# A change to a kernel

A Trainium2 kernel in raw Bass. Each change is traced through the code before it is run; then its result is given, and at the end why.

## The inputs

From the reference program:

~~~python
kernel_name = 'mk_gnn_preln_d4_gnn_r32_5a5eee'
~~~

The reference program's inputs, by name, type and shape:

~~~text
x: float32 [50000, 128]
src: int32 [50000]
dst: int32 [50000]
edge_weight: float32 [50000]
L0_gnn_W1: float32 [128, 128]
L0_gnn_b1: float32 [128]
L0_gnn_W2: float32 [128, 128]
L0_gnn_b2: float32 [128]
L1_gnn_W: float32 [128, 256]
L1_gnn_b: float32 [128]
L2_gnn_W_self1: float32 [128, 256]
L2_gnn_W_neigh1: float32 [128, 256]
L2_gnn_b1: float32 [256]
L2_gnn_W_self2: float32 [256, 128]
L2_gnn_W_neigh2: float32 [256, 128]
L2_gnn_b2: float32 [128]
L3_gnn_We1: float32 [257, 128]
L3_gnn_be1: float32 [128]
L3_gnn_We2: float32 [128, 128]
L3_gnn_be2: float32 [128]
L3_gnn_Wu1: float32 [256, 128]
L3_gnn_bu1: float32 [128]
L3_gnn_Wu2: float32 [128, 128]
L3_gnn_bu2: float32 [128]
L3_gnn_gamma: float32 [128]
L3_gnn_beta: float32 [128]
~~~

## The kernel

This version passes the check below. Parts that the changes do not touch are left out, as marked.

~~~python
from contextlib import ExitStack
import concourse.bass as bass
from concourse import mybir
F32 = mybir.dt.float32
F16 = mybir.dt.float16
I32 = mybir.dt.int32
ALU = mybir.AluOpType
ACT = mybir.ActivationFunctionType
ds = bass.ds
P = 128
NODES = 50000
EDGES = 50000
BLOCKS = 392
TILES = 392
NP = BLOCKS * P
PAD_NODE = NP - 1
FULL = NODES // P
REST = NODES - FULL * P
# ... lines 19 to 22 left out
CH = 4
# ... lines 24 to 26 left out
Q4 = 4
BC = BLOCKS // Q4
GROUPS = BLOCKS // Q4
TURNS = GROUPS // 2
RING = 32
GC = 4
AGR = 52
W4 = Q4 * P
# ... lines 35 to 37 left out
class Chain:
    def __init__(self, eng, sem):
        self.eng, self.sem, self.done, self.i, self.k, self.per = eng, sem, 0, None, 0, 0
# ... lines 41 to 46 left out
    def mark(self, ins):
        ins.then_inc(self.sem, 1)
        if self.i is None:
            self.done += 1
            return self.done
        self.k += 1
        return self.i, self.per, self.done - self.first * self.per + self.k
# ... lines 54 to 57 left out
    def after(self, mark):
        if not isinstance(mark, int):
            mark = mark[0] * mark[1] + mark[2]
        self.eng.wait_ge(self.sem, mark)
    def link(self, ins):
        self.after(self.mark(ins))
def staggered(eng, parts, chain=None, links=0):
    most = max(lag for lag, _ in parts)
    first = max(1, (most + 3) // 2)
    first += (TURNS - first) % 2
    for n in range(2 * first):
        for lag, do in parts:
            if n >= lag:
                do(*divmod(n - lag, 2))
    with eng.Fori(first, TURNS - 1, 2) as i:
        if chain:
            chain.turn(i, 2 * links, first)
        for b in range(4):
            for lag, do in parts:
                back, parity = divmod(b - lag, 2)
                do(i + back, parity)
        if chain:
            chain.over(TURNS)
    for n in range(GROUPS, GROUPS + most):
        for lag, do in parts:
            if n - lag < GROUPS:
                do(*divmod(n - lag, 2))
def program(nc, a, out):
    with ExitStack() as ctx, ExitStack() as early:
        def sb(name, shape, dt=F32):
            return ctx.enter_context(nc.sbuf_tensor(name, shape, dt))
        def tmp(name, shape, dt=F32):
            return early.enter_context(nc.sbuf_tensor(name, shape, dt))
        def sem(name):
            return ctx.enter_context(nc.semaphore(name))
        def pair(name):
            return [sem(f"{name}{k}") for k in range(2)]
# ... lines 95 to 108 left out
        def q(t):
            return t.rearrange("p (j d) -> p j d", j=Q4)
# ... lines 111 to 123 left out
        w1 = sb("w1", [P, P]); w2 = sb("w2", [P, P]); wlT = sb("wlT", [P, 2, P])
        w31 = sb("w31", [P, 2, 2 * P])
        ws1, wn1 = w31[:, 0, :], w31[:, 1, :]
        w42 = sb("w42", [P, 2, 2, P])
        we1 = sb("we1", [P, 2, P])
        wu1 = sb("wu1", [P, 2, P]); wu2 = sb("wu2", [P, P])
        b1col = sb("b1col", [P, 2]); bu1col = sb("bu1col", [P, 1])
        b1bc = sb("b1bc", [P, P]); we1c = sb("we1c", [P, P])
# ... lines 132 to 138 stand in the diff
        iota_i = tmp("iota_i", [P, STEPS], I32); iota_h = tmp("iota_h", [P, BLOCKS], F16)
        upper = tmp("upper", [P, P]); upper_h = tmp("upper_h", [P, P], F16)
        lower_h = tmp("lower_h", [P, P], F16); ones_h = tmp("ones_h", [P, P], F16)
        part_i = tmp("part_i", [P, 1], I32); part_f = tmp("part_f", [P, 1])
        cut_i = tmp("cut_i", [P, TILES], I32)
# ... lines 144 to 152 stand in the diff
        cnt = tmp("cnt", [BC, Q4]); cntk = tmp("cntk", [BC, Q4]); big = tmp("big", [BC, 1])
        pair_in = tmp("pair_in", [BC, Q4, 2]); rho = tmp("rho", [BC, Q4]); before = tmp("before", [BC, Q4])
        before_i = tmp("before_i", [BC, Q4], I32); first = tmp("first", [BC, Q4]); start = tmp("start", [BC, Q4])
        diag = tmp("diag", [BC, Q4, BC]); blk = tmp("blk", [BC, Q4])
        tri = tmp("tri", [BC, BLOCKS]); prec = tmp("prec", [BC, Q4, BLOCKS]); perm = tmp("perm", [BC, Q4, BLOCKS])
# ... lines 158 to 169 left out
        pack = [tmp(f"pack{k}", [P, CH, 4], I32) for k in range(2)]
        e_in = tmp("e_in", [BC, Q4, P * 4], I32); e_f = tmp("e_f", [BC, P]); e_dst = tmp("e_dst", [BC, Q4, P])
        sel = tmp("sel", [BC, 2, STEPS])
        wl = tmp("wl", [P, 2 * P]); we2 = tmp("we2", [P, P]); we2T = tmp("we2T", [P, P]); be2col = tmp("be2col", [P, 1])
# ... lines 174 to 180 stand in the diff
        H = sb("H", [P, 2, 2, W4])
        ES = sb("ES", [P, 2, W4])
        RB = [w42[0:1, :, :, :].rearrange("p h k d -> p (h k d)"), w31[0:1, :, :].rearrange("p h d -> p (h d)")]
        banks = ctx.enter_context(nc.psum_tensor("banks", [P, 8 * W4], F32))
# ... lines 185 to 193 stand in the diff
        s_dg = sem("degree_rank_order"); s_dgt = sem("degree_rows"); s_dgc = sem("degree_rows_read"); s_dr = sem("degree_rows_stored")
        s_tabm = sem("table_products"); s_tabr = sem("table_reads"); s_ge = sem("table_masks")
        s_diag = sem("diag_made"); s_base = sem("rank_bases"); s_rk = sem("rank_onehots")
        s_rank = sem("rank_products"); s_rr = sem("rank_reads"); s_pack = pair("rows_packed")
        s_scat = pair("rows_placed"); s_el = sem("sorted_loaded"); s_ec = sem("sorted_cast")
        s_et = sem("sorted_turned"); s_er = sem("sorted_read"); s_sel = sem("tile_masks"); s_selm = sem("tile_products")
        s_rel = sem("walk_ready"); s_wt = sem("weights_turned"); s_ezero = sem("message_tail_zeroed"); s_tq = sem("message_steps_stored"); s_steps = sem("message_steps_loaded")
        tiles_ready = sem("tiles_ready"); win_done = sem("windows_done"); oh_ready = sem("onehots_ready")
        ev_act = sem("sums_copied"); ev_first = sem("first_sums_copied")
        chunk_in = [sem(f"chunk_gathered{k}") for k in range(RING // GC)]
        idx_own = sem("indices_copied")
        paced = sem("paced")
        link_v = sem("vector_link")
        s_var = sem("variances_made"); s_sd = sem("deviations_made"); s_pre = sem("rows_prepared"); s_ho = sem("rows_normed"); s_tr = sem("rows_turned"); s_ht = sem("turned_copied")
        s_mm = sem("products_made"); s_t1 = sem("table_copied"); s_t2 = sem("state_added")
        s_mma = sem("hidden_products"); s_hid = sem("hidden_made"); s_fin = sem("output_made")
        s_row = sem("rows_scaled")
        s_es = sem("edges_summed"); s_gl = sem("messages_made")
# ... lines 212 to 221 stand in the diff
        def turns(d, w, i=0):
            return i * TURN[w][min(d, 6)] + TURNS * sum(TURN[w][:d])
        def need(eng, s, value):
            if not isinstance(value, int) or value > 0:
                eng.wait_ge(s, value)
        def settled(eng, d):
            for what, sems in (("st", st), ("sv", sv), ("sh", sh)):
                for k in range(2):
                    need(eng, sems[k], turns(d + 1, what))
        why = "counts of edges and blocks bound every entry"
        def entries(eng, table, n, most):
            return [nc.s_assert_within(v, 0, most, skip_runtime_bounds_check_because=why) for v in
                    nc.values_load_multi_w_load_instructions(table, engines=[eng.engine], min_val=0, max_val=most,
                                                             skip_runtime_bounds_check_because=why)[1]]
# ... lines 236 to 241 stand in the diff
        def half_of(d, b, k):
            if d == 4:
                return [ps[7 - 3 * h].rearrange("p (j k d) -> p j k d", j=2, k=2)[:, :, k, :] for h in range(2)]
            return [banks[:, 5 * W4:7 * W4].rearrange("p (j k d) -> p j k d", j=Q4, k=2)[:, :, k, :]]
# ... lines 246 to 248 left out
        def stand(eng):
            eng.sem_inc(paced, 1)
        @block.sync
        def _(sp):
# ... lines 253 to 255 left out
            for t, name in ((src_o, "src"), (dst_o, "dst"), (ew_o, "edge_weight")):
                sp.dma_start(t[0:whole, :], a[name][0:whole * full].rearrange("(p c) -> p c", c=full)).then_inc(s_load, 16)
                sp.dma_start(t[whole:whole + 1, 0:EDGES - whole * full],
                             a[name][whole * full:EDGES].rearrange("(p c) -> p c", p=1)).then_inc(s_load, 16)
# ... lines 260 to 279 left out
            for dst_, src_ in loads:
                sp.dma_start(dst_, src_, allow_slow_non_contiguous=True).then_inc(s_w, 16)
            sp.wait_ge(s_const, 3)
            sp.dma_start(e_d[TILES * P:(TILES + US) * P].rearrange("(t p) d -> p t d", p=P),
# ... lines 284 to 312 stand in the diff
                g = 2 * i + b
                for j, r in enumerate(spots(g)):
                    if isinstance(g, int) and g == GROUPS - 1 and j >= 2:
                        part = slice((j - 2) * (REST // 2), (j - 1) * (REST // 2))
                        sp.dma_start(q(x_rank[g])[part, 2, :], rest(2)[part]).then_inc(sx[b], 16)
                        continue
                    r = nc.s_assert_within(r, 0, (FULL - 1) * P, skip_runtime_bounds_check_because="the last two ranks are the last two blocks")
                    sp.dma_start(q(x_rank[g])[:, j, :], a["x"][ds(r, P), :]).then_inc(sx[b], 16)
            staggered(sp, [(1, store0), (1, by_rank)])
            for k in range(2):
                sp.wait_ge(s_scat[k], 16 * TILES // 2)
# ... lines 324 to 328 left out
            sp.sem_inc(s_tq, 1)
            def placed(d, table, buf, ready, done):
                def do(i, b):
                    g = 2 * i + b
                    sp.wait_ge(ready[0], g + (at(d, ready[1]) + 1))
                    stand(sp)
                    for j, r in enumerate(spots(g)):
                        sp.dma_start(table[ds(r, P), :], q(buf[:, b, :])[:, j, :]).then_inc(done[b], 16)
                return do
            def whole_rows(d, table, buf, ready, done):
                def do(i, b):
                    g = 2 * i + b
                    sp.wait_ge(ready[0], g + (at(d, ready[1]) + 1))
                    stand(sp)
                    sp.dma_start(table[g], Z4(i, b) if buf is H else buf[:, b, :]).then_inc(done[b], 16)
                return do
            def loaded(d, table, buf, free, done):
                def do(i, b):
                    g = 2 * i + b
                    need(sp, free[0], g + (at(d, free[1]) - 1))
                    stand(sp)
                    sp.dma_start(buf[:, b, :] if len(buf.shape) == 3 else buf[:, b, 0, :], table[g]).then_inc(done[b], 16)
                return do
            def kept(d, what, sems):
                for k in range(2):
                    sp.wait_ge(sems[k], turns(d + 1, what))
            staggered(sp, [(0, placed(1, tabs[1], T1, (s_t1, "t1"), st))])
            for k in range(2):
                sp.wait_ge(sx[k], 64 * TURNS)
            def load2(i, b):
# ... lines 359 to 361 left out
                sp.dma_start(XB[:, b, 0:2 * P], x_rank[g][:, 0:2 * P]).then_inc(in_[b], 16)
                if isinstance(g, int) and g == GROUPS - 1:
                    sp.dma_start(q(XB[:, b, :])[0:REST, 2, :], rest(2)).then_inc(in_[b], 16)
                    return
                sp.dma_start(XB[:, b, 2 * P:4 * P], x_rank[g][:, 2 * P:4 * P]).then_inc(in_[b], 16)
# ... lines 367 to 370 left out
            def placed5(i, b):
# ... lines 372 to 376 left out
                for j, r in enumerate(spots(g)):
                    sp.dma_start(pairs.rearrange("(n k) d -> n k d", k=2)[ds(r, P), :, :], T12[:, b, :, j * P:(j + 1) * P]).then_inc(st[b], 16)
# ... lines 379 to 396 left out
            def load_edges(i, b):
                w = 2 * i + b
                for k in range(2):
                    if isinstance(w, int):
                        sp.wait_ge(est[k], 16 * min((w + 5 - k) // 2, TURNS))
# ... lines 402 to 407 left out
                sp.dma_start(M[:, (2 + b) * US:(3 + b) * US, :], e_d[ds(t0, US * P), :].rearrange("(t p) d -> p t d", p=P)).then_inc(etl[b], 16)
# ... lines 409 to 434 left out
        def _(pool):
# ... lines 436 to 441 left out
            nc.gpsimd.iota(iota_i[:], [[1, STEPS]], base=0, channel_multiplier=0).then_inc(s_const, 1)
            nc.gpsimd.iota(part_i[:], [[1, 1]], base=0, channel_multiplier=1).then_inc(s_const, 1)
            pool.wait_ge(s_const, 4)
            nc.gpsimd.affine_select(out=ident[:], in_=zero[:], compare_op=ALU.not_equal, fill=1.0, base=0,
                                    pattern=[[-1, P]], channel_multiplier=1).then_inc(s_const, 1)
            nc.gpsimd.affine_select(out=upper[:], in_=zero[:], compare_op=ALU.is_ge, fill=1.0, base=0,
                                    pattern=[[-1, P]], channel_multiplier=1).then_inc(s_const, 1)
            pool.wait_ge(s_const, 6)
            nc.gpsimd.affine_select(out=dmat[:], in_=ident[:], compare_op=ALU.not_equal, fill=-1.0, base=1,
                                    pattern=[[-1, P]], channel_multiplier=1).then_inc(s_const, 1)
            pool.wait_ge(s_const, 7)
            nc.gpsimd.affine_select(out=dmat[:], in_=dmat[:], compare_op=ALU.not_equal, fill=1.0, base=1 - P,
                                    pattern=[[-1, P]], channel_multiplier=1).then_inc(s_const, 1)
            with pool.Fori(0, CHUNKS // 2) as i:
                for b in range(2):
                    pool.wait_ge(s_pack[b], i + 1)
                    stand(pool)
                    for j in range(CH):
                        nc.gpsimd.indirect_dma_start(
                            out=edges, out_offset=bass.IndirectOffsetOnAxis(ap=pos_i[b][:, j:j + 1], axis=0),
                            in_=pack[b][:, j, :], in_offset=None).then_inc(s_scat[b], 16)
# ... lines 463 to 466 left out
            def lists(turn, h, both):
                col = turn * (16 * GC) + h * (8 * GC)
# ... lines 469 to 473 left out
            def phase(ph, table):
                for k in range(2):
                    pool.wait_ge(st[k], turns(ph + 1, "st"))
                edge = ph == 5
                per = 2 if edge else RING // GC
                def arrived(c, turn):
# ... lines 480 to 486 left out
                    pool.sem_inc(tiles_ready, GC)
                def chunk(turn, c, free, between=None):
# ... lines 489 to 492 left out
                    if free is not None:
                        pool.wait_ge(*free)
# ... lines 495 to 535 left out
                phase(ph, pairs if ph == 5 else tabs[ph % 2])
        @block.scalar
        def _(act):
            def copy(dst_, src_):
                return nc.scalar.activation(dst_, src_, ACT.Copy)
# ... lines 541 to 559 stand in the diff
                    last.then_inc(s_ho, 1)
                return do
            def deviations(d, free):
                def do(i, b):
                    g = 2 * i + b
                    act.wait_ge(s_var, g + (at(d, "var") + 1))
                    need(act, free[0], g + free[1] - 1)
                    stand(act)
                    nc.scalar.activation(SD[:, b, :], MV[:, b, :, 1], ACT.Sqrt, bias=epsc[:, 0:1]).then_inc(s_sd, 1)
                return do
            def turned(d):
                def do(i, b):
                    g = 2 * i + b
                    act.wait_ge(s_tr, g + (at(d, "tr") + 1))
                    if d in (4, 6):
                        need(act, s_mma, g + (at(d, "mma") - 1))
                    elif d != 3:
                        need(act, s_mm, g + (at(d, "mm") - 1))
                    if d in (3, 5):
                        need(act, sh[b], turns(d, "sh", i))
                    stand(act)
                    copy(HT[:, b, :], ps[3] if d == 0 else pt).then_inc(s_ht, 1)
                return do
            def turned_stored(d, table):
                def do(i, b):
                    g = 2 * i + b
                    act.wait_ge(s_ht, g + (at(d, "ht") + 1))
                    stand(act)
                    act.dma_start(table[g], HT[:, b, :]).then_inc(sh[b], 16)
                return do
            def product(d):
                def do(i, b):
                    g = 2 * i + b
                    act.wait_ge(s_mm, g + (at(d, "mm") + 1))
                    need(act, st[b], turns(d, "st", i))
                    stand(act)
                    from_ = [q(ps[6 + b] if d == 0 else ps[5 + b])] if d < 2 else half_of(d, b, 0)
                    for part, bank in zip(parts_of(d, T1[:, b, :]), from_):
                        last = copy(part, bank)
                    last.then_inc(s_t1, 1)
                return do
            def sums(ph):
                def do(i, b):
                    w = 2 * i + b
                    spot = entries(act, tab_a[0:1, ds(w, 1), :].rearrange("o w k -> o (w k)"), 4, AGR * W4)
                    spot[0:2] = [nc.s_assert_within(x, 0, 3 * W4, skip_runtime_bounds_check_because=why) for x in spot[0:2]]
                    act.wait_ge(win_done, w + (WINS * ph + 1))
                    used = "var" if ph + 1 in (2, 3, 5) else "pre"
                    need(act, s_var if used == "var" else s_pre, w + (at(ph + 1, used) - 2))
                    need(act, ev_act, w + WINS * ph)
                    stand(act)
                    copy(AG[:, ds(spot[2], W4)], banks[:, ds(spot[0], W4)]).then_inc(ev_first, 1)
                    copy(AG[:, ds(spot[3], W4)], banks[:, ds(spot[1], W4)]).then_inc(ev_act, 1)
# ... lines 613 to 619 stand in the diff
                    nc.scalar.activation(sg_lo[:, c, :], iota_f[:, 0:P], ACT.Sign, bias=slo[:, ds(col, 1)])
                    nc.scalar.activation(sg_hi[:, c, :], iota_f[:, 0:BLOCKS], ACT.Sign, bias=shi[:, ds(col, 1)]).then_inc(s_sg, 1)
            act.wait_ge(s_sb, 1)
# ... lines 623 to 644 stand in the diff
            staggered(act, [(0, sums(0)), (2, turned(1)), (1, normed(1, Z)), (3, product(1))])
            settled(act, 1)
            staggered(act, [(4, normed(2, None)), (1, sums(1)), (4, turned(2)), (5, product(2)), (3, deviations(2, (s_pre, at(2, "pre"))))])
            settled(act, 2)
            staggered(act, [(1, sums(2)), (3, deviations(3, (s_pre, at(3, "pre")))), (5, turned(3)), (3, normed(3, None)), (5, turned_stored(3, h3_d))])
            def hidden4(i, b):
# ... lines 651 to 655 left out
                nc.scalar.activation(H[:, b, 1, :], ps[6], ACT.Relu, bias=b1col[:, 1:2]).then_inc(s_hid, 1)
# ... lines 657 to 665 left out
            def hidden6(i, b):
# ... lines 667 to 670 left out
                nc.scalar.activation(H[:, b, 1, :], ps[5], ACT.Gelu, bias=bu1col[:, 0:1]).then_inc(s_hid, 1)
            def copied6(i, b):
# ... lines 673 to 677 left out
                copy(T1[:, b, :], held(i, b)).then_inc(s_pre, 1)
# ... lines 679 to 681 left out
        def _(pe):
            mm = nc.tensor.matmul
            pe.wait_ge(s_cv, 4)
            pe.wait_ge(s_w, 16 * (NLOADS - 1))
            for h in range(2):
                nc.tensor.transpose(ps[6][:, h * P:(h + 1) * P], wl[:, h * P:(h + 1) * P], ident[:, :])
            nc.tensor.transpose(ps[6][:, 2 * P:3 * P], we2[:, :], ident[:, :]).then_inc(s_wt, 1)
# ... lines 689 to 703 stand in the diff
            mm(ps[5][:, 0:BLOCKS], dmat[:, :], steps_c[:, :], start=True, stop=True).then_inc(s_df, 1)
            pe.wait_ge(s_deg, 2)
            for k in range(Q4):
                last = mm(ps[2][0:BC, k:k + 1], deg[:, k * BC:(k + 1) * BC], ones[:, 0:1], start=True, stop=True)
# ... lines 708 to 740 left out
            def ranked(i, b):
                g = 2 * i + b
                for k in range(CH):
                    c = b * CH + k
                    bank = ps[4 + c % 2][:, 0:BLOCKS]
                    pe.wait_ge(s_rk, g * CH + (k + 1))
                    pe.wait_ge(s_rr, g * CH + (k + 1))
                    mm(bank, ones_h[:, :], oh_bk[:, (c - 1) % (2 * CH), :], start=False, stop=False, skip_group_check=True)
                    mm(bank, lower_h[:, :], oh_bk[:, (c - 2) % (2 * CH), :], start=False, stop=False, skip_group_check=True)
                    mm(bank, upper_h[:, :], oh_bk[:, c, :], start=False, stop=False, skip_group_check=True).then_inc(s_rank, 1)
            def turn_rows(d, src_):
                def do(i, b):
                    g = 2 * i + b
                    if d in (4, 6):
                        pe.wait_ge(s_pre, g + (at(d, "pre") + 1))
                    else:
                        pe.wait_ge(s_ho, g + (at(d, "ho") + 1))
                    need(pe, s_ht, g + at(d, "ht"))
                    if d == 4:
                        need(pe, s_t1, g + (at(4, "t1") - 2))
                        need(pe, s_t2, g + (at(4, "t2") - 2))
                    for j in range(Q4):
                        last = nc.tensor.transpose(q(ps[3] if d == 0 else pt)[:, j, :], q(src_[:, b, :])[:, j, :], ident[:, :])
                    last.then_inc(s_tr, 1)
                return do
            def products(d, w):
                def do(i, b):
                    g = 2 * i + b
                    pe.wait_ge(s_ht, g + (at(d, "ht") + 1))
                    need(pe, s_t1, g + at(d, "t1") - (1 if d < 2 else 0))
                    if d in (2, 5):
                        need(pe, s_t2, g + at(d, "t2"))
                    for j in range(Q4):
                        lhs = q(HT[:, b, :])[:, j, :]
                        if d < 2:
                            last = mm(q(ps[6 + b] if d == 0 else ps[5 + b])[:, j, :], lhs, w, start=True, stop=True)
                        else:
                            half = ps[5 + j // 2][:, (j % 2) * 2 * P:(j % 2 + 1) * 2 * P]
# ... lines 779 to 785 stand in the diff
                w = TABW[kind]
                if kind >= 2:
                    pe.wait_ge(s_tabr, kind - 1)
                for c in range(Q4):
                    pe.wait_ge(s_ge, n + 1)
                    n += 1
                    mm(ps[6 + kind % 2][:, 0:w], ones[0:BC, :], ge[:, 0:w], start=(c == 0), stop=(c == Q4 - 1)).then_inc(s_tabm, 1)
# ... lines 793 to 807 left out
            def walk(ph):
# ... lines 809 to 815 left out
                def do(i, b):
# ... lines 817 to 826 left out
                    if ph < 5:
                        pe.wait_ge(tiles_ready, ((v[15] >> 16) & 511) + (TILES * ph + 1))
# ... lines 829 to 843 left out
            def hidden4(i, b):
                g = 2 * i + b
                pe.wait_ge(s_ht, g + (at(4, "ht") + 1))
                pe.wait_ge(in_[b], turns(4, "in", i) + 16)
# ... lines 848 to 852 left out
            def out4(i, b):
                g = 2 * i + b
                pe.wait_ge(s_hid, g + (at(4, "hid") + 1))
                pe.wait_ge(s_ht, g + (at(4, "ht") + 3) if not isinstance(g, int) else at(4, "ht") + min(g + 3, GROUPS))
# ... lines 857 to 865 left out
            def hidden6(i, b):
                g = 2 * i + b
                pe.wait_ge(s_ht, g + (at(6, "ht") + 1))
                pe.wait_ge(in_[b], turns(6, "in", i) + 32)
# ... lines 870 to 875 left out
                mm(ps[5], cm[:, :], RB[b], start=False, stop=True).then_inc(s_mma, 1)
# ... lines 877 to 883 left out
        @block.vector
        def _(dve):
            v = nc.vector
            chain = Chain(dve, link_v)
# ... lines 888 to 895 stand in the diff
            v.tensor_copy(part_f[:], part_i[:])
            v.tensor_copy(upper_h[:], upper[:])
            v.tensor_copy(ones_h[:], ones[:])
            link(v.memset(zero_h[:], 0.0))
# ... lines 900 to 905 stand in the diff
                link(v.tensor_scalar(cut_i[:], t[:], 7, None, ALU.logical_shift_right))
                link(v.tensor_copy(hi[:, 0:TILES], cut_i[:]))
            v.tensor_scalar(slo[:], slo[:], -1.0, 0.5, ALU.mult, ALU.add)
            link(v.tensor_scalar(shi[:], shi[:], -1.0, 0.5, ALU.mult, ALU.add))
            dve.sem_inc(s_sb, 1)
            dve.wait_ge(s_w, 16 * (NLOADS - 1))
            dve.sem_inc(s_cv, 1)
# ... lines 913 to 920 left out
            def spread(d, b, src_, into=None):
                for j in range(Q4):
                    last = v.bn_stats(ST[:, b, j, :], q(src_)[:, j, :])
                link(last)
                stand(dve)
                for j in range(Q4):
                    last = v.bn_aggr(MV[:, b, j, :] if into is None else into[j], ST[:, b, j, :])
                return last
            def hist(i, b):
                g = 2 * i + b
                for c in range(CH):
                    col = g * CH + c
# ... lines 933 to 944 stand in the diff
            v.memset(sg_hi, 0.0)
            dve.wait_ge(s_deg, 2)
            for k in range(Q4):
                v.tensor_scalar(blk[:, k:k + 1], part_f[0:BC, :], float(k * BC), None, ALU.add)
            link(v.tensor_scalar(big[:, :], part_f[0:BC, :], float((Q4 - 1) * BC + 1 - FULL), 0.0, ALU.add, ALU.max))
            link(v.tensor_scalar(big[:, :], big[:, :], float(1 << 20), None, ALU.mult))
            dve.wait_ge(s_df, 1)
# ... lines 952 to 958 stand in the diff
            link(v.tensor_copy(cnt[:, :], ps[2][0:BC, 0:Q4]))
            v.tensor_copy(cntk[:, 0:Q4 - 1], cnt[:, 0:Q4 - 1])
            v.tensor_tensor(cntk[:, Q4 - 1:Q4], cnt[:, Q4 - 1:Q4], big[:, :], ALU.add)
            v.memset(pair_in[:, :, 0], 1.0)
# ... lines 963 to 975 left out
            dve.sem_inc(s_pr, 1)
# ... lines 977 to 995 left out
            v.tensor_copy(degr[:, :], ps[0][:, 0:BLOCKS]).then_inc(s_dg, 1)
            dve.wait_ge(s_dg, 1)
            v.tensor_scalar(ndr[:, :], degr[:, :], 1.0, None, ALU.max).then_inc(s_clamp, 1)
# ... lines 999 to 1001 left out
            v.tensor_copy(dgT[:, :], ps[3][0:BC, :]).then_inc(s_dgc, 1)
            def rank_onehot(col, c):
                v.tensor_scalar(oh_bk[:, c % (2 * CH), :], iota_h[:, :], dhi[:, ds(col, 1)], None, ALU.is_equal).then_inc(s_rk, 1)
            dve.wait_ge(s_base, 1)
# ... lines 1006 to 1033 stand in the diff
                for c in range(Q4):
                    if n:
                        dve.wait_ge(s_tabm, n)
                    n += 1
                    col = (first if kind == 2 else start)[:, c:c + 1]
                    v.tensor_scalar(ge[:, 0:TABW[kind]], iota_f[0:BC, lo:lo + TABW[kind]], col, None, ALU.is_ge).then_inc(s_ge, 1)
# ... lines 1040 to 1043 left out
                else:
                    ins = v.scalar_tensor_tensor(ls_row[:, :], got[0:1, 0:TILES], -1.0, iota_f[0:1, 0:TILES], ALU.add, ALU.add)
                link(ins)
                dve.sem_inc(s_tabr, 1)
# ... lines 1048 to 1087 left out
            for n in range(3 * Q4):
# ... lines 1089 to 1100 left out
                if k == 1:
                    v.tensor_scalar(dstT[:, part], got, 2.0, 1.0, ALU.mult, ALU.add).then_inc(s_er, 1)
                else:
                    v.tensor_copy((srcT, dstT, ewT)[k][:, part], got).then_inc(s_er, 1)
            for c in range(Q4):
                if c:
                    dve.wait_ge(s_selm, 2 * c - 1)
                v.tensor_scalar(sel[:, 0, :], t_bc[:, :], blk[:, c:c + 1], None, ALU.is_equal).then_inc(s_sel, 1)
                if c:
                    dve.wait_ge(s_selm, 2 * c)
                v.tensor_scalar(sel[:, 1, :], b_row[0:BC, :], rho[:, c:c + 1], None, ALU.is_equal).then_inc(s_sel, 1)
# ... lines 1112 to 1116 left out
            dve.sem_inc(s_rel, 1)
# ... lines 1118 to 1122 left out
            def onehots(ph):
                def do(i, b):
                    w = 2 * i + b
                    need(dve, win_done, w + (WINS * ph - 1))
                    lanes = (lanes_p if ph in (0, 1, 2, 4) else lane[:, :]).rearrange("p (o d) -> p o d", o=1).broadcast_to([P, US, P])
                    ids = dstrel[:, ds(w * US, US)].rearrange("p (s o) -> p s o", o=1).broadcast_to([P, US, P])
                    v.tensor_tensor(OH[:, b * US:(b + 1) * US, :], lanes, ids, ALU.is_equal).then_inc(oh_ready, 1)
# ... lines 1130 to 1148 left out
            def walked(d, col, bias):
                marks = {}
                def roots(i, b):
# ... lines 1152 to 1172 left out
                def stats(i, b):
# ... lines 1174 to 1185 left out
            def added(d, other, done, what):
                def do(i, b):
                    g = 2 * i + b
                    dve.wait_ge(s_t1, g + (at(d, "t1") + 1))
                    need(dve, done[b], turns(d, what, i))
                    for part, bank, more in zip(parts_of(d, T2[:, b, :]), half_of(d, b, 1), other(i, b)):
                        last = v.tensor_tensor(part, bank, more, ALU.add)
                    last.then_inc(s_t2, 1)
                return do
            settled(dve, 1)
            roots, offsets, biased, summed_rows, stats, variances = walked(2, ndr, b2_p)
# ... lines 1197 to 1199 left out
            roots, offsets, biased, summed_rows, stats, variances = walked(3, rdr, lb_p)
# ... lines 1201 to 1214 left out
            roots, offsets, biased, summed_rows, stats, variances = walked(5, rdr, None)
# ... lines 1216 to 1267 left out
~~~

## The check

Each version is built for the chip and then run in the instruction-level simulator with its race detector on. The run must end, and the outputs must be finite and agree with the reference within bounds. A version can fail by a data race, a semaphore race, a deadlock, NaN or inf, wrong values, a read of memory that it has not written, or a refusal by the build. The simulator fills memory that was never written with NaN and refuses most reads of bytes that still belong to an earlier tile.

## Change 1, to the kernel above

~~~diff
--- before.py
+++ after.py
@@ -132,7 +132,7 @@
         wm = sb("wm", [P, P]); cm = sb("cm", [1, P])
         b2bc = sb("b2bc", [P, P]); gam = sb("gam", [P, P]); bet = sb("bet", [P, P]); lbbc = sb("lbbc", [P, P])
         sb2bc = sb("sb2bc", [P, P]); be1bc = sb("be1bc", [P, P]); bu2bc = sb("bu2bc", [P, P])
-        XB = sb("XB", [P, 2, W4]); Z = sb("Z", [P, 2, W4]); HO = sb("HO", [P, 2, W4]); HT = sb("HT", [P, 2, W4])
+        XZ = sb("XZ", [P, 4, W4]); XB = XZ[:, 0:2, :]; Z = XZ[:, 2:4, :]; HO = sb("HO", [P, 2, W4]); HT = sb("HT", [P, 2, W4])
         T12 = sb("T12", [P, 2, 2, W4]); T1 = T12[:, :, 0, :]; T2 = T12[:, :, 1, :]; src2T = sb("src2T", [P, TILES], I32)
         MV = sb("MV", [P, 2, Q4, 2]); ST = sb("ST", [P, 2, Q4, 6]); SC = sb("SC", [P, 2, Q4]); BI = sb("BI", [P, 2, Q4]); SD = sb("SD", [P, 2, Q4]); epsc = sb("epsc", [P, 1])
         src_o = tmp("src_o", [P, TILES], I32); dst_o = tmp("dst_o", [P, TILES], I32); ew_o = tmp("ew_o", [P, TILES])
@@ -144,9 +144,8 @@
         slo = tmp("slo", [P, TILES]); shi = tmp("shi", [P, TILES])
         dlo = tmp("dlo", [P, TILES]); dhi = tmp("dhi", [P, TILES + 1])
         oh_lo = tmp("oh_lo", [P, 4, P], F16); oh_hi = tmp("oh_hi", [P, 4, BLOCKS], F16)
-        sg_lo = tmp("sg_lo", [P, 4, P], F16)
+        sg_lo = tmp("sg_lo", [P, 4, P], F16); edge4 = tmp("edge4", [P, TILES, 4], I32)
         steps_c = tmp("steps_c", [P, BLOCKS]); steps_d2 = tmp("steps_d2", [P, BLOCKS]); dmat = tmp("dmat", [P, P])
-        mvx = tmp("mvx", [P, BLOCKS, 2])
         oh_bk = tmp("oh_bk", [P, 2 * CH, BLOCKS], F16)
         junk = tmp("junk", [P, 2, BLOCKS])
         deg = tmp("deg", [P, BLOCKS]); dego = tmp("dego", [P, BLOCKS]); degr = tmp("degr", [P, BLOCKS]); dclamp = tmp("dclamp", [P, BLOCKS])
@@ -174,7 +173,6 @@
         ones = tmp("ones", [P, P]); zero = tmp("zero", [P, P])
         iota_f = tmp("iota_f", [P, STEPS]); nsrc = tmp("nsrc", [P, BLOCKS]); tab_q = tmp("tab_q", [1, WINS, STEPW], I32)
         sg_hi = oh_bk[:, CH:2 * CH, :]
-        sdx, scx, bix = steps_d2, steps_c, dclamp
         early.close()
         AG = sb("AG", [P, (AGR + 1) * W4])
         M = sb("M", [P, RING, P]); OH = sb("OH", [P, 2 * US, P])
@@ -185,9 +183,9 @@
         ps = [banks[:, k * W4:(k + 1) * W4] for k in range(8)]
         pt = ps[4]
         lanes_p, b1_p, b2_p, lb_p = (ps[7][:, k * P:(k + 1) * P] for k in range(4))
-        s_clamp = sem("degrees_clamped"); s_pow = sem("roots_made"); s_norm = sem("norms_made"); s_sb = sem("sign_biases_made"); s_sg = sem("signs_made"); s_df = sem("steps_differenced"); s_const = sem("consts_made"); s_cv = sem("consts_cast"); s_load = sem("edges_loaded")
+        s_clamp = sem("degrees_clamped"); s_pow = sem("roots_made"); s_sb = sem("sign_biases_made"); s_sg = sem("signs_made"); s_df = sem("steps_differenced"); s_const = sem("consts_made"); s_cv = sem("consts_cast"); s_load = sem("edges_loaded")
         s_pad = sem("padding_set"); s_w = sem("weights_loaded")
-        s_oh = sem("hist_onehots"); s_hist = sem("hist_columns")
+        s_oh = sem("hist_onehots"); s_so = sem("source_onehots"); s_hist = sem("hist_columns")
         s_deg = sem("degrees_read"); s_cnt = sem("block_counts")
         s_cd = sem("count_diag"); s_cr = sem("count_rows"); s_pr = sem("precedence"); s_ro = sem("rank_sums")
         s_pm = sem("permutation"); s_dt = sem("degrees_turned"); s_dd = sem("degrees_turned_read"); s_dp = sem("degrees_permuted")
@@ -212,10 +210,10 @@
         in_ = pair("rows_loaded"); late = pair("late_loaded")
         st = pair("table_stored"); sv = pair("state_stored"); sh = pair("turned_stored"); sx = pair("x_copied")
         est = pair("messages_stored"); etl = pair("messages_loaded")
-        ONE = {"pre": [0] + [1] * 6, "var": [1, 0, 1, 1, 0, 1, 1], "sd": [0, 0, 1, 1, 0, 1, 1], "ho": [1, 1, 1, 1, 0, 1, 0], "tr": [1] * 7, "ht": [1] * 7,
+        ONE = {"pre": [1] * 7, "var": [1, 0, 1, 1, 0, 1, 1], "sd": [1, 0, 1, 1, 0, 1, 1], "ho": [1, 1, 1, 1, 0, 1, 0], "tr": [1] * 7, "ht": [1] * 7,
                "mm": [1, 1, 1, 0, 1, 1, 1], "t1": [1, 1, 1, 0, 1, 1, 0], "t2": [0, 0, 1, 0, 1, 1, 0],
                "row": [0, 0, 1, 1, 0, 1, 0], "mma": [0, 0, 0, 0, 1, 0, 1], "hid": [0, 0, 0, 0, 1, 0, 1]}
-        TURN = {"in": [64, 0, 32, 16, 16, 16, 32], "late": [0, 0, 0, 0, 16, 0, 16], "st": [16, 64, 64, 64, 64, 64, 64],
+        TURN = {"in": [32, 0, 32, 16, 16, 16, 32], "late": [0, 0, 0, 0, 16, 0, 16], "st": [16, 64, 64, 64, 64, 64, 64],
                 "sv": [0, 0, 16, 16, 16, 16, 0], "sh": [0, 0, 0, 16, 0, 16, 0]}
         def at(d, w):
             return GROUPS * sum(ONE[w][:d])
@@ -236,6 +234,11 @@
         def held(i, b):
             k = i % (AGR // 2)
             return AG[:, ds(k * (2 * W4) + b * W4, W4)]
+        def rows_of(i, b):
+            k = i % 2
+            return XZ[:, :, :].rearrange("p k d -> p (k d)")[:, ds(k * (2 * W4) + b * W4, W4)]
+        def by_vector(b):
+            return CH - 1 - b
         def Z4(i, b):
             k = i % 2
             return H[:, :, :, :].rearrange("p k b d -> p (k b d)")[:, ds(k * (2 * W4) + b * W4, W4)]
@@ -284,29 +287,12 @@
                          zero[:, :].rearrange("p (t d) -> p t d", t=1).broadcast_to([P, US, P])).then_inc(s_ezero, 16)
             def rest(d):
                 return a["x"][FULL * P:NODES] if d < 6 else out[FULL * P:NODES]
-            x_rows = a["x"][0:(GROUPS - 1) * W4].rearrange("(g j p) d -> g p j d", j=Q4, p=P)
-            def rows_for(free):
-                def do(i, b):
-                    load0(i, b, free)
-                return do
-            def load0(i, b, free):
-                g = 2 * i + b
-                need(sp, free, g - 1)
-                stand(sp)
-                if not isinstance(g, int) or g < GROUPS - 1:
-                    for h in range(2):
-                        sp.dma_start(q(XB[:, b, :])[:, 2 * h:2 * h + 2, :], x_rows[g][:, 2 * h:2 * h + 2, :]).then_inc(in_[b], 16)
-                    return
-                r0 = (GROUPS - 1) * W4
-                sp.dma_start(q(XB[:, b, :])[:, 0:2, :], a["x"][r0:r0 + 2 * P].rearrange("(j p) d -> p j d", p=P)).then_inc(in_[b], 16)
-                sp.dma_start(q(XB[:, b, :])[0:REST, 2, :], rest(0)).then_inc(in_[b], 16)
             def store0(i, b):
                 sp.wait_ge(s_t1, 2 * i + b + 1)
                 stand(sp)
                 sp.dma_start(rows(tabs[0], 2 * i + b), q(T1[:, b, :])).then_inc(st[b], 16)
             def spots(g):
                 return entries(sp, tab_s[0:1, ds(g * Q4, Q4)], Q4, (BLOCKS - 1) * P)
-            staggered(sp, [(1, rows_for(s_var))])
             sp.wait_ge(s_dgc, 1)
             sp.dma_start(deg_row.rearrange("(k c) p -> c k p", k=Q4), q(dgT[:, :])).then_inc(s_dr, 16)
             def by_rank(i, b):
@@ -541,19 +527,14 @@
             def normed(d, src_):
                 def do(i, b):
                     g = 2 * i + b
-                    if d == 0:
-                        act.wait_ge(in_[b], i * 32 + (TURNS * 32 + 32))
-                    else:
-                        act.wait_ge(s_pre, g + (at(d, "pre") + 1))
+                    act.wait_ge(s_pre, g + (at(d, "pre") + 1))
                     need(act, s_tr, g + (at(d, "tr") - 1))
                     if d == 3:
                         need(act, st[b], turns(3, "st", i))
                     stand(act)
                     for j in range(Q4):
-                        cell = q(Z4(i, b) if d in (2, 3, 5) else src_[:, b, :])[:, j, :]
-                        if d == 0:
-                            last = nc.scalar.activation(q(HO[:, b, :])[:, j, :], cell, ACT.Relu, bias=bix[:, ds(g * Q4 + j, 1)], scale=scx[:, ds(g * Q4 + j, 1)])
-                        elif d == 1:
+                        cell = q(rows_of(i, b) if d == 0 else Z4(i, b) if d in (2, 3, 5) else src_[:, b, :])[:, j, :]
+                        if d == 1:
                             last = nc.scalar.activation(q(HO[:, b, :])[:, j, :], cell, ACT.Relu, bias=0.0, scale=nsr[:, ds(g * Q4 + j, 1)])
                         else:
                             last = nc.scalar.activation(q(HO[:, b, :])[:, j, :], cell, ACT.Relu, bias=BI[:, b, j:j + 1], scale=SC[:, b, j:j + 1])
@@ -613,7 +594,7 @@
                 return do
             def signs(i, b):
                 g = 2 * i + b
-                for c in range(CH):
+                for c in range(by_vector(b)):
                     col = g * CH + c
                     need(act, s_hist, col - 3)
                     stand(act)
@@ -623,22 +604,22 @@
             staggered(act, [(0, signs)])
             act.wait_ge(s_clamp, 1)
             for t in (nsrc, nsr, ndr):
-                nc.scalar.activation(t[:, :], t[:, :], ACT.Sqrt)
-            nc.scalar.activation(sdx[:, :], mvx[:, :, 1], ACT.Sqrt, bias=epsc[:, 0:1]).then_inc(s_pow, 1)
-            act.wait_ge(s_norm, 1)
+                last = nc.scalar.activation(t[:, :], t[:, :], ACT.Sqrt)
+            last.then_inc(s_pow, 1)
             x_rows = a["x"][0:(GROUPS - 1) * W4].rearrange("(g j p) d -> g p j d", j=Q4, p=P)
             def rows0(i, b):
                 g = 2 * i + b
-                need(act, s_ho, g - 1)
+                need(act, s_ho, g - 3)
                 stand(act)
+                into = q(rows_of(i, b))
                 if not isinstance(g, int) or g < GROUPS - 1:
                     for h in range(2):
-                        act.dma_start(q(XB[:, b, :])[:, 2 * h:2 * h + 2, :], x_rows[g][:, 2 * h:2 * h + 2, :]).then_inc(in_[b], 16)
+                        act.dma_start(into[:, 2 * h:2 * h + 2, :], x_rows[g][:, 2 * h:2 * h + 2, :]).then_inc(in_[b], 16)
                     return
                 r0 = (GROUPS - 1) * W4
-                act.dma_start(q(XB[:, b, :])[:, 0:2, :], a["x"][r0:r0 + 2 * P].rearrange("(j p) d -> p j d", p=P)).then_inc(in_[b], 16)
-                act.dma_start(q(XB[:, b, :])[0:REST, 2, :], a["x"][FULL * P:NODES]).then_inc(in_[b], 16)
-            staggered(act, [(5, product(0)), (4, turned(0)), (3, normed(0, XB)), (1, rows0)])
+                act.dma_start(into[:, 0:2, :], a["x"][r0:r0 + 2 * P].rearrange("(j p) d -> p j d", p=P)).then_inc(in_[b], 16)
+                act.dma_start(into[0:REST, 2, :], a["x"][FULL * P:NODES]).then_inc(in_[b], 16)
+            staggered(act, [(7, product(0)), (6, turned(0)), (5, normed(0, None)), (1, rows0), (3, deviations(0, (s_pre, at(0, "pre"))))])
             act.wait_ge(s_rel, 1)
             act.wait_ge(s_tq, 17)
             settled(act, 0)
@@ -689,15 +670,19 @@
             pe.wait_ge(s_wt, 2)
             mm(ps[7][:, 0:P], we2T[:, :], wu1[:, 1, :], start=True, stop=True)
             mm(ps[7][0:1, P:2 * P], be2col[:, :], wu1[:, 1, :], start=True, stop=True).then_inc(s_wt, 1)
-            for k in range(2):
+            for k in (0, 1, 4):
                 mm(ps[k][:, 0:BLOCKS], zero_h[:, 0:P], oh_bk[:, 0, :], start=True, stop=False, skip_group_check=True)
             def counted(i, b):
                 g = 2 * i + b
+                mine = by_vector(b)
                 for c in range(CH):
                     pe.wait_ge(s_oh, g * CH + (c + 1))
                     mm(ps[1][:, 0:BLOCKS], oh_lo[:, c, :], oh_hi[:, c, :], start=False, stop=False, skip_group_check=True)
-                    pe.wait_ge(s_sg, g * CH + (c + 1))
-                    mm(ps[0][:, 0:BLOCKS], sg_lo[:, c, :], sg_hi[:, c, :], start=False, stop=False, skip_group_check=True).then_inc(s_hist, 1)
+                    if c < mine:
+                        pe.wait_ge(s_sg, i * 5 + (b * 3 + c + 1))
+                    else:
+                        pe.wait_ge(s_so, i * 3 + (b + c - mine + 1))
+                    mm(ps[0 if c < mine else 4][:, 0:BLOCKS], sg_lo[:, c, :], sg_hi[:, c, :], start=False, stop=False, skip_group_check=True).then_inc(s_hist, 1)
             staggered(pe, [(0, counted)])
             pe.wait_ge(s_const, 8)
             pe.wait_ge(s_deg, 1)
@@ -779,7 +764,7 @@
                             last = mm(half, lhs, w, start=True, stop=True)
                     last.then_inc(s_mm, 1)
                 return do
-            staggered(pe, [(0, ranked), (2, products(0, w1[:, :])), (1, turn_rows(0, HO))])
+            staggered(pe, [(0, ranked), (7, products(0, w1[:, :])), (6, turn_rows(0, HO))])
             pe.wait_ge(s_t1, GROUPS)
             n = 0
             for kind in range(3):
@@ -888,8 +873,7 @@
             link = chain.link
             v.memset(oh_bk[:], 0.0)
             v.memset(dhi[:, TILES:TILES + 1], 0.0)
-            for k in range(2):
-                v.memset(pack[k][:], 0)
+            v.memset(edge4[:, :, 3], 0)
             dve.wait_ge(s_const, 6)
             v.tensor_copy(iota_f[:], iota_i[:]).then_inc(s_cv, 1)
             v.tensor_copy(iota_h[:], iota_i[:, 0:BLOCKS]).then_inc(s_cv, 1)
@@ -900,6 +884,8 @@
             v.tensor_tensor(lower_h[:], ones_h[:], upper_h[:], ALU.subtract).then_inc(s_cv, 1)
             dve.wait_ge(s_cv, 3)
             dve.wait_ge(s_load, 96)
+            for f, t in enumerate((src_o[:, :], dst_o[:, :], ew_o[:, :].bitcast(I32))):
+                v.tensor_copy(edge4[:, :, f], t)
             for t, lo, hi in ((src_o, slo, shi), (dst_o, dlo, dhi)):
                 link(v.tensor_scalar(cut_i[:], t[:], P - 1, None, ALU.bitwise_and))
                 link(v.tensor_copy(lo[:], cut_i[:]))
@@ -933,12 +919,10 @@
                     need(dve, s_hist, col - 3)
                     v.tensor_scalar(oh_lo[:, c, :], iota_h[:, 0:P], dlo[:, ds(col, 1)], None, ALU.is_equal)
                     v.tensor_scalar(oh_hi[:, c, :], iota_h[:, :], dhi[:, ds(col, 1)], None, ALU.is_equal).then_inc(s_oh, 1)
-            def pre0(i, b):
-                g = 2 * i + b
-                dve.wait_ge(in_[b], i * 32 + 32)
-                link(spread(0, b, XB[:, b, :]))
-                v.tensor_copy(mvx[:, ds(g * Q4, Q4), :], MV[:, b, :, :]).then_inc(s_var, 1)
-            staggered(dve, [(0, hist), (1, pre0)], chain, 2)
+                    if c >= by_vector(b):
+                        v.tensor_scalar(sg_lo[:, c, :], iota_h[:, 0:P], slo[:, ds(col, 1)], 0.5, ALU.add, ALU.is_equal)
+                        v.tensor_scalar(sg_hi[:, c, :], iota_h[:, :], shi[:, ds(col, 1)], 0.5, ALU.add, ALU.is_equal).then_inc(s_so, 1)
+            staggered(dve, [(0, hist)])
             dve.wait_ge(s_hist, TILES)
             v.tensor_copy(steps_c[:, :], ps[0][:, 0:BLOCKS]).then_inc(s_deg, 1)
             v.tensor_copy(deg[:, :], ps[1][:, 0:BLOCKS]).then_inc(s_deg, 1)
@@ -952,7 +936,7 @@
             link(v.tensor_copy(steps_d2[:, :], ps[5][:, 0:BLOCKS]))
             v.tensor_tensor(dego[:, 1:BLOCKS], steps_d2[:, 1:BLOCKS], steps_d2[:, 0:BLOCKS - 1], ALU.subtract)
             link(v.tensor_tensor(dego[:, 0:1], steps_d2[:, 0:1], steps_d2[:, BLOCKS - 1:BLOCKS], ALU.add))
-            link(v.tensor_scalar(dego[:, :], dego[:, :], 0.25, None, ALU.mult))
+            link(v.scalar_tensor_tensor(dego[:, :], dego[:, :], 0.25, ps[4][:, 0:BLOCKS], ALU.mult, ALU.add))
             dve.sem_inc(s_deg, 1)
             v.tensor_scalar(nsrc[:, :], dego[:, :], 1.0, None, ALU.max)
             dve.wait_ge(s_cnt, 1)
@@ -1006,28 +990,52 @@
             rank_onehot(0, 0)
             dve.sem_inc(s_rr, 2)
             dve.wait_ge(s_pow, 1)
-            link(v.reciprocal(nsrc[:, :], nsrc[:, :]))
             v.reciprocal(nsr[:, :], nsr[:, :])
             v.reciprocal(ndr[:, :], ndr[:, :])
-            link(v.reciprocal(scx[:, :], sdx[:, :]))
-            link(v.tensor_tensor(scx[:, :], scx[:, :], nsrc[:, :], ALU.mult))
-            link(v.scalar_tensor_tensor(bix[:, :], mvx[:, :, 0], -1.0, scx[:, :], ALU.mult, ALU.mult))
-            dve.sem_inc(s_norm, 1)
-            def rank(i, b):
-                g = 2 * i + b
-                for k in range(CH):
+            link(v.reciprocal(nsrc[:, :], nsrc[:, :]))
+            def rank(k):
+                def do(i, b):
+                    g = 2 * i + b
                     c = b * CH + k
                     rank_onehot(g * CH + (k + 1), c + 1)
                     dve.wait_ge(s_rank, g * CH + (k + 1))
                     v.tensor_tensor_reduce(junk[:, c % 2, :], ps[4 + c % 2][:, 0:BLOCKS], oh_bk[:, c, :], 1.0, 0.0,
                                            ALU.mult, ALU.add, posf[:, c:c + 1]).then_inc(s_rr, 1)
+                return do
+            marks0 = {}
+            def stats0(i, b):
+                dve.wait_ge(in_[b], turns(0, "in", i) + 32)
+                for j in range(Q4):
+                    last = v.bn_stats(ST[:, b, j, :], q(rows_of(i, b))[:, j, :])
+                marks0["stats"] = chain.mark(last)
+            def variances0(i, b):
+                chain.after(marks0["stats"])
+                stand(dve)
+                for j in range(Q4):
+                    last = v.bn_aggr(MV[:, b, j, :], ST[:, b, j, :])
+                last.then_inc(s_var, 1)
+            def roots0(i, b):
+                g = 2 * i + b
+                dve.wait_ge(s_sd, g + 1)
+                need(dve, s_ho, g - 1)
+                marks0["roots"] = chain.mark(v.reciprocal(SC[:, b, :], SD[:, b, :]))
+            def scales0(i, b):
+                g = 2 * i + b
+                chain.after(marks0["roots"])
+                stand(dve)
+                marks0["scales"] = chain.mark(v.tensor_tensor(SC[:, b, :], SC[:, b, :], nsrc[:, ds(g * Q4, Q4)], ALU.mult))
+            def offsets0(i, b):
+                chain.after(marks0["scales"])
+                v.scalar_tensor_tensor(BI[:, b, :], MV[:, b, :, 0], -1.0, SC[:, b, :], ALU.mult, ALU.mult).then_inc(s_pre, 1)
+            def placed_rows(i, b):
+                g = 2 * i + b
                 dve.wait_ge(s_rr, g * CH + (CH + 2))
                 need(dve, s_scat[b], i * (16 * CH))
                 stand(dve)
-                for f, t in enumerate((src_o[:, :], dst_o[:, :], ew_o[:, :].bitcast(I32))):
-                    v.tensor_copy(pack[b][:, :, f], t[:, ds(g * CH, CH)])
+                v.tensor_copy(pack[b][:, :, :], edge4[:, ds(g * CH, CH), :])
                 v.tensor_copy(pos_i[b][:, :], posf[:, b * CH:(b + 1) * CH]).then_inc(s_pack[b], 1)
-            staggered(dve, [(0, rank)])
+            staggered(dve, [(0, rank(0)), (4, roots0), (0, rank(1)), (3, stats0), (4, scales0), (0, rank(2)), (3, variances0), (4, offsets0),
+                            (0, rank(3)), (0, placed_rows)], chain, 3)
             n = 0
             for kind in range(3):
                 lo = 512 * kind if kind < 2 else 0
~~~

### Trace

1. Hunks in order.
- XB and Z become halves of one tensor XZ [P, 4, W4].
- edge4 [P, TILES, 4] I32 is added; mvx and the aliases sdx, scx, bix go.
- s_norm goes and s_so arrives. ONE["pre"][0] and ONE["sd"][0] become 1; TURN["in"][0] goes from 64 to 32.
- rows_of (slot from i % 2 and b) and by_vector (3 or 2) are added.
- SP loses its first pass over x (load0).
- normed(0) reads rows_of, SC and BI.
- signs covers 3 or 2 columns; the ACT roots shrink; rows0 uses four slots; the ACT lags are now 7, 6, 5, 1, 3.
- PE zeroes ps[4] and counts into ps[0] or ps[4]; its phase 0 lags are 7 and 6.
- DVE fills edge4, makes some source one-hots, adds ps[4] into dego, and mixes rank with stats0, variances0, roots0, scales0, offsets0 and placed_rows.

2. Histogram counts. ACT makes 3 columns at b=0 and 2 at b=1. PE waits `s_sg, i * 5 + (b * 3 + c + 1)`: i=0 gives 1, 2, 3, then 4, 5; i=48 ends at 245, which is 49*5. For s_so, b=0 c=3 gives i*3+1, and b=1 c=2, 3 give i*3+2 and i*3+3; the last is 147. All match.
Slot c=2 alternates between ACT and DVE. Both sides run `need(..., s_hist, col - 3)`, so column col-4 has been consumed. This closes.

3. Source values. slo = 0.5 - s. DVE tests iota + slo == 0.5, true only at iota = s; small halves are exact in fp32. The sign columns in ps[0] still take 0.25 after differencing, and the one-hot columns in ps[4] are added once. `scalar_tensor_tensor(dego, dego, 0.25, ps[4]...)` has one PSUM tensor input, which is legal. The read follows `dve.wait_ge(s_hist, TILES)`. ps[4] is zeroed with start=True before counting. The later reuse of ps[4] by PE begins in left-out lines; the printed `pe.wait_ge(s_rk...)` in ranked comes after the DVE read.

4. edge4. Column 3 is zeroed and columns 0 to 2 are copied after s_load 96, long before placed_rows, with many links between. The pack copy takes all four fields, so the removed pack memset is not missed. Net growth is 6272 - 3136 = 3136 bytes of tmp space; the total cannot be formed from the printed lines.

5. Phase 0 counters. offsets0 increments s_pre once per group, deviations s_sd once, variances0 s_var once: each 98, agreeing with ONE. chain links: stats0, roots0 and scales0 mark once each, so 3 per group, as passed to staggered. in_[b] gains 32 per group and TURN gives 32 per i. These close.

6. MV, SD, SC, BI reuse. variances0(g) runs at DVE step g+3, after roots0(g-2) at step g+2 waited s_sd g-1, so ACT has read MV; offsets0(g-2) is earlier on DVE than stats0(g), whose mark variances0(g) waits for. deviations(g) waits s_pre g-1, so roots0(g-2) has read SD. roots0 waits s_ho g-1, so normed(g-2) has read SC and BI. This closes.

7. Deadlock? DVE step m: roots0(m-4) needs deviations(m-4), at ACT step m-1. That follows turned(m-7), which needs PE step m-1, whose ranked(m-1) needs only DVE step m-1. normed(m-6) at ACT step m-1 needs offsets0(m-6), DVE step m-2. The cycle does not close.

8. rows_of slots: group g sits in slot g % 4. rows0(g) waits `need(act, s_ho, g - 3)`, so normed(g-4) has read the slot, and stats0(g-4) precedes that through s_pre. The bytes are free. The last group, 97, leaves part of slot 1 unloaded, but loads of group 93 left finite values there.

9. Is in_[b] still sound with four slots and two semaphores? Groups g and g-2 both increment in_[g % 2]. stats0(g-2) waits `in_[b], turns(0, "in", i) + 32`. If load g is issued before that wait has passed, its increments can fill the count. The Trainium skill's page on DMA warns of exactly this: two DMAs in flight on one semaphore let a wait pass before the earlier has landed, and asks for one semaphore per in-flight slot; completion is not FIFO per issuing engine.

10. Middle trip. Load g is issued at ACT step g+1, after turned(g-5) in the same step. That waits for PE turn_rows(g-5), at PE step g+1, after ranked(g+1). ranked(g+1) at k=3 waits s_rk 4(g+1)+4, which needs rank(2) of DVE step g+1. In the DVE order rank(2) follows stats0(g-2). So from g=5 on, load g does follow the wait for load g-2, through this long route.

11. First trips. turned starts at ACT step 6, so the route of step 10 is absent for g below 5. ACT step 1 issues load 0, step 2 load 1, step 3 load 2. In step 3 the order is rows0(2), then deviations(0); `need(act, s_ho, -1)` emits nothing. No wait lies between load 0 and load 2. Both put two DMAs of 16 on in_[0], up to 64.
stats0(0) waits in_[0] >= 32. One DMA of load 0 and one of load 2 can meet it, with the other half of group 0 not landed. Does another wait order load 2 behind stats0(0)? The last ACT wait before the loop is `act.wait_ge(s_clamp, 1)`, which precedes any stats0. None does.

12. The same holds for load 3 (ACT step 4): it follows deviations(0), hence stats0(0), but not stats0(1), which is at DVE step 4. Load 4 (step 5) follows normed(0), hence offsets0(0) and, before it on DVE, stats0(1), but not stats0(2) at DVE step 5. So the waits of groups 0, 1 and 2 are all open to later increments. A detector that asks which increments can meet a wait reports this whatever the actual timing; the bytes may well have landed, since DVE does many rank operations first.

13. Remaining places. Z aliasing slots 2 and 3 is first used in phase 1, after settled(dve, 0). nsrc is linked after its reciprocal and before scales0. These close.

14. Weighing: counts, values and buffer reuse hold. The one fault is the shared in_[b] in the first trips, present on every schedule as a missing order and met when stats0(0) waits. Stale data would be a consequence only under some timing. The forecast is a semaphore race on in_[0].

Verdict before the run: it fails with a semaphore race (chance of passing: 17 in 100).

### Result

The version failed with a semaphore race.

~~~text
SemaphoreRace: DVE (I-27455) waits for semaphore $181 rows_loaded0 >= 32, which can be met by Activation (I-9549) (incremented it to 16), Activation (I-9550) (incremented it to 32) and also by Activation (I-9555) (incremented it to 48), Activation (I-9556) (incremented it to 64): on hardware the wait may pass after either.
~~~

## Trying a fix

Steps 9, 11 and 12 found this: stats0(0)'s wait for rows_loaded0 >= 32 can be met by load 0's increments to 16 and 32 or load 2's to 48 and 64, all issued by ACT. Load g must follow the landing of load g-2; one wait in rows0 supplies that for both semaphores.

~~~diff
--- before.py
+++ after.py
@@ -611,4 +611,5 @@
                 g = 2 * i + b
                 need(act, s_ho, g - 3)
+                need(act, in_[b], turns(0, "in", i))
                 stand(act)
                 into = q(rows_of(i, b))
~~~

Load g now starts after in_[b] has reached 32*i, the full count of every earlier load on that semaphore. Its increments therefore follow those that stats0(g-2) counts, and neither in_[0] nor in_[1] can be met early. The new wait depends only on DMAs already issued, so it closes no cycle, and the four slots stay. Counts and space are unchanged. What remains is a later fault in the mixed DVE phase or in left-out lines. Chance of passing: 84 in 100.

The patched version passed the check.

The run confirms that the added wait closes the race; the patched version was not run on a chip. It cures: load g starts only once load g-2 has landed. The text before the run says that load g "must" follow that landing, which is stricter than the rule; placing load g behind `stats0(g-2)`'s wait would also do. The four slots stay; given up is the flight of loads g and g-2 at once. The wait also covers load 97 against group 95, which step 10 misses.

## Why change 1 failed

The rule, from the message and the Trainium skill's DMA page: increments of a later DMA must not be able to meet a wait meant for an earlier one. Before the change, `need(act, s_ho, g - 1)` put load g behind `normed(g-2)`, which itself waited on `in_[b]`. The change relaxed this to `need(act, s_ho, g - 3)`, which emits no wait for loads 0 to 3 and otherwise reaches back only to `normed(g-4)`. On a chip, by that page, early engine completions of a later DMA can fill the count over stale rows; whether this timing would show it was not run.

The trace in hindsight. The forecast was right. Step 11 decided it, with step 9 on the shared semaphore and step 10 on why the route through PE begins only at g=5. Step 10 is false for the last load: ACT issues load 97 in its step 98, but `ranked(98)` does not exist and `ranked(97)` follows only `stats0(94)`, so load 97 is not ordered behind the wait of `stats0(95)`. Steps 12 and 14 therefore miss that group 95 is open as well. The message confirms group 0 of step 12; it does not name groups 1 and 2. The wait of the patched version covers them and group 95 too. Step 13 on Z rests partly on left-out lines, and step 12's remark that the bytes may have landed is a guess about timing. The patched version settles in the simulator the doubts on deadlock and values.

To carry over. When a load ring is deepened and its gate relaxed, check that each semaphore still has one load in flight, or that later loads follow the wait. Trace the first trips, where `need` drops its wait and indirect orderings have not yet begun, and the last, where they have ended.
